# A change to a kernel

A Trainium2 kernel in raw Bass. Each change is traced through the code before it is run; then its result is given, and at the end why.

## The inputs

From the reference program:

~~~python
kernel_name = 'mk_adaln_d1_jaxref_r8_5af3c6'
_drawn_inputs = setup_inputs
def setup_inputs(seed: int=0):
    np.random.seed(seed)
    _w = jnp.asarray
    def _L0_attn_setup():
        import jax, jax.numpy as jnp
        import numpy as np
        B, T, D_MODEL, N_HEADS = (2, 256, 128, 16)
        key = jax.random.key(seed)
        ks = jax.random.split(key, 5)
        w_scale = 0.02
        return {'x': jax.random.normal(ks[0], (B, T, D_MODEL), jnp.float32), 'Wq': jax.random.normal(ks[1], (D_MODEL, D_MODEL), jnp.float32) * w_scale, 'Wk': jax.random.normal(ks[2], (D_MODEL, D_MODEL), jnp.float32) * w_scale, 'Wv': jax.random.normal(ks[3], (D_MODEL, D_MODEL), jnp.float32) * w_scale, 'Wo': jax.random.normal(ks[4], (D_MODEL, D_MODEL), jnp.float32) * w_scale}
    _L0_attn_in = _L0_attn_setup()
    def _L0_ffn_setup():
        import jax, jax.numpy as jnp
        import numpy as np
        B, S, H, E = (2, 1024, 128, 8)
        SCALE = 0.5
        key = jax.random.key(seed)
        k1, k2 = jax.random.split(key)
        x = jax.random.normal(k1, (B, S, H), dtype=jnp.float32)
        gate_w = jax.random.normal(k2, (E, H), dtype=jnp.float32) * 0.02
        coeff = SCALE * (1.0 + 0.05 * jnp.arange(E, dtype=jnp.float32))
        expert_w = coeff[:, None, None] * jnp.eye(H, dtype=jnp.float32)
        return {'x': x, 'gate_w': gate_w, 'expert_w': expert_w}
    _L0_ffn_in = _L0_ffn_setup()
    _L0_c = _w((lambda *s: np.random.randn(*s).astype(np.float32) * 0.05)(4, 128))
    _L0_wmod = _w((lambda *s: np.random.randn(*s).astype(np.float32) * 0.05)(128, 6 * 128) * 128 ** (-0.5))
    _d = {'L0_attn_x': _L0_attn_in['x'], 'L0_attn_Wq': _L0_attn_in['Wq'], 'L0_attn_Wk': _L0_attn_in['Wk'], 'L0_attn_Wv': _L0_attn_in['Wv'], 'L0_attn_Wo': _L0_attn_in['Wo'], 'L0_ffn_gate_w': _L0_ffn_in['gate_w'], 'L0_ffn_expert_w': _L0_ffn_in['expert_w'], 'L0_c': _L0_c, 'L0_wmod': _L0_wmod}
    _x0 = _d['L0_attn_x']
    _d['L0_attn_x'] = jax.random.normal(jax.random.fold_in(jax.random.key(seed), 1), (4, 512, 128), dtype=_x0.dtype)
    del _x0
    return _d
def setup_inputs(seed=0):
    import zlib
    import numpy as np
    out = dict(_drawn_inputs(seed))
    spreads = {}
    factors = {'L0_attn_Wq': 8.0,
     'L0_attn_Wk': 8.0,
     'L0_attn_Wv': 8.0,
     'L0_attn_Wo': 8.0,
     'L0_ffn_gate_w': 4.057}
    for name, (base, spread) in spreads.items():
        noise = np.random.default_rng([zlib.crc32(name.encode()), seed]).standard_normal(out[name].shape)
        drawn = base * np.exp(spread * noise) if base else spread * noise
        out[name] = jnp.asarray(drawn.astype(out[name].dtype))
    for name, factor in factors.items():
        out[name] = (out[name] * factor).astype(out[name].dtype)
    return out
~~~

## The kernel

This version passes the check below. Parts that the changes do not touch are left out, as marked.

~~~python
import concourse.bass as bass
# ... lines 2 to 8 stand in the diff
    H = 16
    DH = D // H
    E = gwT.shape[1]
    TT = T // 128
    PAIRS = H // 2
    QUADS = H // 4
    NP = B * PAIRS
# ... lines 16 to 24 stand in the diff
             [(0, 1, 384, 0), (2, 3, 128, 384)],
             [(1, 2, 256, 0)]]
# ... lines 27 to 46 stand in the diff
            b = g // 8 - ahead
            if 0 <= b < B and not (ahead == -1 and b == 0):
# ... lines 49 to 55 stand in the diff
        dve = sum(name in BY_DVE for name, _ in USES[:n])
        return dve, n - dve
    def by_dve(name, n):
        return emptied(USE[name, n] + 1)[0]
    def by_act(name, n):
        return emptied(USE[name, n] + 1)[1]
    NORMS = [("norm1", 0)]
    for g in range(LAST):
# ... lines 64 to 68 left out
    with ctx:
        def sb(name, shape, dt=f32):
            return ctx.enter_context(nc.sbuf_tensor(name, shape, dt))
        def pb(name):
            return ctx.enter_context(nc.psum_tensor(name, [128, 512], f32))
        def sem(name):
            return ctx.enter_context(nc.semaphore(name))
        wq_sb, wk_sb, wv_sb, wo_sb = (sb(n, [D, D]) for n in ("wq_sb", "wk_sb", "wv_sb", "wo_sb"))
        gw_sb = sb("gw_sb", [D, E])
        ew_in = sb("ew_in", [D, E, D])
        ew_sb = sb("ew_sb", [D, E, D])
        wmod_sb = sb("wmod_sb", [D, 6 * D])
# ... lines 81 to 87 stand in the diff
        gates = sb("gates", [D, 2, B])
        gate_sign, gate_size = sb("gate_sign", [D, 2, B]), sb("gate_size", [D, 2, B])
        x_sb = sb("x_sb", [128, B, TT, D])
        stats = sb("stats", [128, TT, 6])
        meanvar = sb("meanvar", [128, TT, 2])
        var_eps = sb("var_eps", [128, TT])
        half_bits = sb("half_bits", [128, TT], i32)
        rstd = sb("rstd", [128, TT])
        newton = sb("newton", [128, TT])
        normed = sb("normed", [128, TT, D])
        hT = sb("hT", [D, T])
        proj = sb("proj", [128, 2, T])
        rest = sb("rest", [128, 2, T])
        parts = sb("parts", [128, 2, 3, T], bf16)
        q_stack = [sb(f"q_stack{i}", [128, PAIRS * T], bf16) for i in range(2)]
        k_stack = [sb(f"k_stack{i}", [128, PAIRS * T], bf16) for i in range(2)]
        v_aug = sb("v_aug", [128, 2, TT, H, 32])
        scored = sb("scored", [128, 4, 512], bf16)
        maxima = sb("maxima", [128, 2, TT, 4])
        neg_max = sb("neg_max", [128, 2, TT, 4, 2], bf16)
        maxT = sb("maxT", [8, 2, T], bf16)
        probs = sb("probs", [128, 2, 4, PW])
        headsT = sb("headsT", [128, T])
        inv_sum = sb("inv_sum", [128, TT, 4])
        attn = sb("attn", [128, TT, D])
        attnT = sb("attnT", [D, T])
        backT = sb("backT", [D, 2, T])
        x1 = sb("x1", [128, 2, TT, D])
        h2T = sb("h2T", [D, T])
        top = sb("top", [128, TT])
        is_top = sb("is_top", [128, TT, E])
# ... lines 119 to 127 stand in the diff
        e_bank = pb("e_bank")
# ... lines 129 to 134 stand in the diff
        experts_ready = sem("experts_ready")
        silu_exp = sem("silu_exp")
        silu_done = sem("silu_done")
        mod_summed = sem("mod_summed")
        mod_copied = sem("mod_copied")
        mod_ready = sem("mod_ready")
        rsqrt_begun = sem("rsqrt_begun")
        norm_done = sem("norm_done")
# ... lines 143 to 149 stand in the diff
        a_emptied = sem("a_emptied")
        b_filled = sem("b_filled")
        b_emptied = sem("b_emptied")
        maxima_split = sem("maxima_split")
        max_rows = [sem(f"max_rows{i}") for i in range(2)]
        zeroed = sem("zeroed")
# ... lines 156 to 201 stand in the diff
                        sp.wait_ge(side_by_act, by_act(name, n))
                        for c in range(4):
                            pair = (4 * n + c) // 2 % PAIRS
# ... lines 205 to 212 stand in the diff
            sp.wait_ge(stored, 16 * B)
        @block.gpsimd
        def _(pool):
            steps = [0]
            def link(ins):
                steps[0] += 1
                ins.then_inc(pool_step, 1)
                pool.wait_ge(pool_step, steps[0])
            def norm(n, src):
                pool.wait_ge(rsqrt_begun, n + 1)
                for _ in range(3):
                    link(nc.gpsimd.tensor_tensor(newton[:, :], rstd[:, :], rstd[:, :], ALU.mult))
                    link(nc.gpsimd.tensor_tensor(newton[:, :], newton[:, :], var_eps[:, :], ALU.mult))
                    link(nc.gpsimd.tensor_scalar(newton[:, :], newton[:, :], -0.5, 1.5, ALU.mult, ALU.add))
                    link(nc.gpsimd.tensor_tensor(rstd[:, :], rstd[:, :], newton[:, :], ALU.mult))
                if n >= 1:
                    pool.wait_ge(side_filled, USE[NORMS[n - 1]] + 1)
                for t in range(TT):
                    last = nc.gpsimd.tensor_scalar(normed[:, t, :], src[:, t, :], meanvar[:, t, 0:1],
                                                   rstd[:, t:t + 1], ALU.subtract, ALU.mult)
                last.then_inc(norm_done, 1)
# ... lines 234 to 246 stand in the diff
            norms = 0
# ... lines 248 to 255 stand in the diff
            for g in range(LAST):
                for k in range(3):
                    if k == 0 and 0 <= g - LAG < NP:
                        pair = g - LAG
                        for par in range(2):
                            pool.wait_ge(b_emptied, 6 * pair + par + 1)
                            diag = probs[:, pair // 2 % 2, 2 * (pair % 2) + par, 0:512]\
                                .rearrange("p (t q) -> p t q", t=TT)
                            nc.gpsimd.affine_select(out=diag, in_=diag, compare_op=ALU.is_ge, fill=0.0, base=0,
                                                    pattern=[[0, TT], [1, 128]], channel_multiplier=-1)\
                                .then_inc(zeroed, 1)
# ... lines 267 to 272 stand in the diff
                        if name == "key":
                            split(1, b)
                        if name == "attn_back":
                            norm(norms, x1[:, b % 2, :, :])
                            norms += 1
        @block.tensor
        def _(pe):
            def fill(task):
                dve, act = emptied(USE[task])
                if dve:
                    pe.wait_ge(side_by_dve, dve)
                if act:
                    pe.wait_ge(side_by_act, act)
            def turned(dst, src, idn, n=TT):
                for t in range(n):
# ... lines 288 to 306 stand in the diff
                if name in ("query", "key", "value"):
                    pe.wait_ge(side_by_act, by_act("norm1", n))
                if name == "query":
                    last = nc.tensor.matmul(side[:, :], wq_sb[:, :], hT[:, :], start=True, stop=True)
                if name == "key":
                    last = nc.tensor.matmul(side[:, :], wk_sb[:, :], hT[:, :], start=True, stop=True)
                if name == "value":
                    for t in range(TT):
                        last = nc.tensor.matmul(side[:, 128 * t:128 * t + 128], hT[:, 128 * t:128 * t + 128],
                                                wv_sb[:, :], start=True, stop=True)
                if name == "maxima":
                    pe.wait_ge(maxima_split, n + 1)
                    last = turned(side[0:8, 0:256].bitcast(bf16),
                                  lambda t: neg_max[:, n % 2, t, :, :].rearrange("p c s -> p (c s)"), identb_sb[:, :])
                if name == "heads_back":
                    pe.wait_ge(v_emptied, n + 1)
                    last = turned(side, lambda t: headsT[:, 128 * t:128 * t + 128], ident_sb[:, :])
                if name == "attn":
                    pe.wait_ge(side_by_dve, by_dve("heads_back", QUADS * n + QUADS - 1))
                    last = turned(side, lambda t: attn[:, t, :], ident_sb[:, :])
                if name == "outproj":
                    pe.wait_ge(side_by_act, by_act("attn", n))
                    last = nc.tensor.matmul(side[:, :], wo_sb[:, :], attnT[:, :], start=True, stop=True)
                if name == "attn_back":
                    pe.wait_ge(side_by_act, by_act("outproj", n))
                    last = turned(side, lambda t: backT[:, 0, 128 * t:128 * t + 128], ident_sb[:, :])
                if name == "gate":
                    pe.wait_ge(side_by_act, by_act("norm2", n))
                    for t in range(TT):
                        last = nc.tensor.matmul(side[:, E * t:E * t + E], h2T[:, 128 * t:128 * t + 128],
                                                gw_sb[:, :], start=True, stop=True)
# ... lines 338 to 346 stand in the diff
                last.then_inc(side_filled, 1)
# ... lines 348 to 355 stand in the diff
                        pe.wait_ge(a_emptied, n - AB + 1)
                    rows = slice(64 * par, 64 * par + R_MAX)
                    for t, keys, at in ASTEP[k]:
                        q0 = pair * T + 128 * t
                        last = nc.tensor.matmul(a_bank[n % AB][:, at:at + keys], q_stack[b % 2][rows, q0:q0 + 128],
                                                k_stack[b % 2][rows, pair * T:pair * T + keys], start=True, stop=True)
                    last.then_inc(a_filled, 1)
            def pass_b(g, k):
                b, pair = divmod(g, PAIRS)
                if k == 0 and g % 2 == 0:
                    pe.wait_ge(max_rows[g // 2 % 2], 64 * (g // 4 + 1))
                for par in range(2):
                    n = 6 * g + 2 * k + par
                    if n >= BB:
                        pe.wait_ge(b_emptied, n - BB + 1)
                    rows = slice(64 * par, 64 * par + (R_END if k == 0 else R_MASK))
                    for kt, qt, cols, at in BSTEP[k]:
                        q0, k0 = pair * T + 128 * qt, pair * T + 128 * kt
# ... lines 374 to 413 stand in the diff
                if name in BY_DVE:
                    return
                act.wait_ge(side_filled, USE[name, n] + 1)
                if name == "norm1":
                    if n == 0:
                        act.wait_ge(mod_ready, 1)
                    ins = nc.scalar.activation(hT[:, :], side[:, :], ACT.Identity, bias=mod_sb[:, 0, n:n + 1],
                                               scale=mod_sb[:, 1, n:n + 1])
# ... lines 422 to 428 stand in the diff
                    act.wait_ge(v_cleared, 2)
                    if n >= 2:
                        act.wait_ge(v_filled, QUADS * (n - 1))
                    ins = nc.scalar.activation(v_aug[:, n % 2, :, :, 0:DH],
                                               side[:, :].rearrange("p (t h d) -> p t h d", t=TT, h=H), ACT.Copy)
                if name == "maxima":
                    if n >= 2:
                        act.wait_ge(max_rows[n % 2], 64 * (n // 2))
                    ins = nc.scalar.activation(maxT[:, n % 2, :], side[0:8, 0:256].bitcast(bf16), ACT.Copy)
                if name == "attn":
                    ins = nc.scalar.activation(attnT[:, :], side[:, :], ACT.Copy)
                if name == "outproj":
# ... lines 441 to 450 stand in the diff
                u = g // 2
                for par in range(2):
                    n = 6 * g + 2 * k + par
                    act.wait_ge(b_filled, n + 1)
                    if u >= 2 and g % 2 == 0 and k == 0 and par == 0:
                        act.wait_ge(v_filled, u - 1)
                    nc.scalar.activation(probs[:, u % 2, 2 * (g % 2) + par, P_AT[k]:P_AT[k] + WIDTH[k]],
                                         b_bank[n % BB][:, 0:WIDTH[k]], ACT.Exp).then_inc(b_emptied, 1)
            act.wait_ge(loaded_c, 16)
            nc.scalar.activation(c_exp[:, :], c_sb[:, :], ACT.Exp, scale=-1.0).then_inc(silu_exp, 1)
            act.wait_ge(mod_summed, 1)
            nc.scalar.activation(mod_sb[:, :, :], e_bank[:, 0:6 * B].rearrange("p (j b) -> p j b", j=6), ACT.Copy)\
                .then_inc(mod_copied, 1)
# ... lines 464 to 479 stand in the diff
        @block.vector
        def _(dve):
            steps = [0]
            def link(ins):
                steps[0] += 1
                ins.then_inc(dve_step, 1)
                dve.wait_ge(dve_step, steps[0])
            def begin_norm(n, src):
                if n >= 1:
                    dve.wait_ge(norm_done, n)
                for t in range(TT):
                    last = nc.vector.bn_stats(stats[:, t, :], src[:, t, :])
                link(last)
                for t in range(TT):
                    last = nc.vector.bn_aggr(meanvar[:, t, :], stats[:, t, :])
# ... lines 495 to 498 left out
                nc.vector.tensor_scalar(rstd[:, :].bitcast(i32), half_bits[:, :], -1.0, float(0x5F3759DF),
                                        ALU.mult, ALU.add).then_inc(rsqrt_begun, 1)
            def task(name, n):
# ... lines 502 to 504 left out
                if name == "heads_back":
                    b, quad = divmod(n, QUADS)
                    if quad == 0 and b >= 1:
                        dve.wait_ge(side_by_act, by_act("attn", b - 1))
                    got = side[:, :].rearrange("p (t c w) -> p t c w", t=TT, c=4)
                    link(nc.vector.reciprocal(inv_sum[:, :, :], got[:, :, :, DH]))
                    dst = attn[:, :, 32 * quad:32 * quad + 32].rearrange("p t (c d) -> p t c d", c=4)
                    nc.vector.tensor_tensor(dst, got[:, :, :, 0:DH],
                                            inv_sum[:, :, :].unsqueeze(3).broadcast_to([128, TT, 4, DH]),
                                            ALU.mult).then_inc(side_by_dve, 1)
                if name == "attn_back":
                    nc.vector.tensor_tensor(x1[:, n % 2, :, :], side[:, :].rearrange("p (t d) -> p t d", t=TT),
                                            x_sb[:, n, :, :], ALU.add).then_inc(side_by_dve, 1)
                if name == "gate":
                    got = side[:, 0:TT * E].rearrange("p (t e) -> p t e", t=TT)
                    link(nc.vector.reduce_max(top[:, :], got, AX.X))
                    nc.vector.tensor_tensor(is_top[:, :, :], got, top[:, :].unsqueeze(2).broadcast_to([128, TT, E]),
                                            ALU.is_equal).then_inc(side_by_dve, 1)
                    dve.wait_ge(side_by_dve, by_dve(name, n))
                    link(nc.vector.tensor_tensor(rank[:, :, :], is_top[:, :, :],
                                                 order_sb[:, :].unsqueeze(1).broadcast_to([128, TT, E]), ALU.mult))
                    link(nc.vector.reduce_max(top[:, :], rank[:, :, :], AX.X))
# ... lines 527 to 538 stand in the diff
                    nc.vector.tensor_tensor(result[:, :, :], side[:, :].rearrange("p (t d) -> p t d", t=TT),
                                            x1[:, n % 2, :, :], ALU.add).then_inc(side_by_dve, 1)
            def pass_a_max(g, k):
                u = g // 2
                for par in range(2):
                    n = 6 * g + 2 * k + par
                    c = 2 * (g % 2) + par
# ... lines 546 to 548 left out
                    for t, keys, at in ASTEP[k]:
                        last = nc.vector.tensor_tensor_reduce(
                            out=scored[:, n % 4, at:at + keys], in0=a_bank[n % AB][:, at:at + keys], in1=causal_sb[:, T - keys:T],
                            scale=1.0, scalar=-3.0e38, op0=ALU.add, op1=ALU.max,
                            accum_out=maxima[:, u % 2, t, c:c + 1])
                    last.then_inc(a_emptied, 1)
                if g % 2 == 1 and k == 2:
                    dve.wait_ge(a_emptied, 6 * (g + 1))
                    if u >= 2:
                        dve.wait_ge(side_filled, USE["maxima", u - 2] + 1)
                    hi, lo = neg_max[:, u % 2, :, :, 0], neg_max[:, u % 2, :, :, 1]
# ... lines 560 to 566 stand in the diff
            link(nc.vector.reciprocal(c_exp[:, :], c_exp[:, :]))
            nc.vector.tensor_tensor(c_silu[:, :], c_exp[:, :], c_sb[:, :], ALU.mult).then_inc(silu_done, 1)
            dve.wait_ge(mod_copied, 1)
            for i in range(2):
                nc.vector.tensor_scalar(gate_sign[:, i, :], mod_sb[:, 3 * i + 2, :], 0.0, 2.0, ALU.is_ge, ALU.mult)
                link(nc.vector.tensor_scalar(gate_size[:, i, :], mod_sb[:, 3 * i + 2, :], -1.0, None, ALU.mult))
                link(nc.vector.tensor_tensor(gate_size[:, i, :], gate_size[:, i, :], mod_sb[:, 3 * i + 2, :], ALU.max))
                link(nc.vector.tensor_scalar(gate_size[:, i, :], gate_size[:, i, :], 0.25, None, ALU.max))
                link(nc.vector.scalar_tensor_tensor(out=gates[:, i, :], in0=gate_sign[:, i, :], scalar=-1.0,
# ... lines 576 to 582 stand in the diff
                    pass_a_max(g, k)
                for name, n in tasks(g, k):
                    task(name, n)
                    if name == "attn_back":
# ... lines 587 to 593 stand in the diff
    import numpy as np
    def bf(v):
        return np.asarray(v).astype(np.dtype("bfloat16"))
    PAIRS = H // 2
    pos = bf(np.arange(T) - T // 2)
    block = np.arange(T) % 128 // 16
    qrows = bf(np.zeros((2, 13, PAIRS, T)))
    krows = bf(np.zeros((2, 15, PAIRS, T)))
    for par in range(2):
        for pair in range(PAIRS):
            left = np.float32(2.0 ** (-8.0 * (2 * pair + par + 1) / H))
            for n in range(3):
                part = bf(left)
                left = np.float32(left - np.float32(part))
                qrows[par, 2 * n, pair] = part
                qrows[par, 2 * n + 1, pair] = pos
                krows[par, 2 * n, pair] = pos
                krows[par, 2 * n + 1, pair] = -part
    krows[:, 6:8] = 1.0
    for s in range(1, 8):
        qrows[:, 5 + s, :, :] = bf(block < s)
# ... lines 615 to 626 stand in the diff
    from concourse import mybir as mb
    from concourse.bass_utils import run_bass_kernel_spmd
    feature = np.array([(2 * pair + par) * 8 + d for par in range(2) for d in range(8) for pair in range(8)])
    arrays = {
        "x": L0_attn_x,
        "wqT": L0_attn_Wq[feature].T,
        "wkT": L0_attn_Wk[feature].T,
        "wvT": L0_attn_Wv.T,
# ... lines 635 to 647 left out
~~~

## The check

Each version is built for the chip and then run in the instruction-level simulator with its race detector on. The run must end, and the outputs must be finite and agree with the reference within bounds. A version can fail by a data race, a semaphore race, a deadlock, NaN or inf, wrong values, a read of memory that it has not written, or a refusal by the build. The simulator fills memory that was never written with NaN and refuses most reads of bytes that still belong to an earlier tile.

## Change 1, to the kernel above

~~~diff
--- before.py
+++ after.py
@@ -2,7 +2,7 @@
 from concourse import mybir
 from contextlib import ExitStack
 def adaln_block(nc, x, wqT, wkT, wvT, woT, gwT, ewT, cT, wmod, qrows, krows, ident, identb, causal,
-                choose, order, out):
+                order, out):
     f32, bf16, i32 = mybir.dt.float32, mybir.dt.bfloat16, mybir.dt.int32
     ALU, ACT, AX = mybir.AluOpType, mybir.ActivationFunctionType, mybir.AxisListType
     B, T, D = x.shape
@@ -16,9 +16,10 @@
     EPS = 1e-5
     R_BIAS, R_PROD, R_MAX, R_MASK = 0, 6, 54, 56
     R_END = 63
-    QPART = [0, 0, 0, 1, 1, 2]
-    KPART = [0, 1, 2, 0, 1, 0]
-    LAG = 3
+    QPART = [0, 1, 2, 0, 1, 0]
+    KPART = [2, 1, 0, 1, 0, 0]
+    RUNS = [(0, 3), (3, 2), (5, 1)]
+    LAG = 4
     AB, BB = 3, 2
     PW = 1280
     BSTEP = [[(t, t, 128, 128 * t) for t in range(TT)],
@@ -27,20 +28,27 @@
     ASTEP = [[(3, 512, 0)], [(2, 384, 0), (0, 128, 384)], [(1, 256, 0)]]
     WIDTH = [512, 512, 256]
     P_AT = [0, 512, 1024]
-    SIDE = {(0, 2): [("gate_onehot", 2)],
-            (1, 0): [("mask0", 2)], (1, 1): [("mask1", 2)], (1, 2): [("mask2", 2)],
-            (2, 0): [("mask3", 2)], (2, 2): [("mask4", 2), ("norm1", -1)],
-            (3, 0): [("mask5", 2)], (3, 1): [("mask6", 2)], (3, 2): [("mask7", 2), ("query", -1)],
-            (4, 1): [("key", -1)], (4, 2): [("attn", 1)],
-            (5, 0): [("outproj", 1)], (5, 1): [("expert_back", 2)], (5, 2): [("attn_back", 1)],
-            (6, 2): [("norm2", 1)], (7, 0): [("value", -1)], (7, 1): [("gate", 1)]}
-    LAST = 8 * (B + 1) + 5 + 1
+    SIDE = {(0, 0): [("norm2", 2)], (0, 2): [("gate", 2)], (1, 2): [("gate_onehot", 2)],
+            (2, 0): [("norm1", -1)], (2, 2): [("query", -1)], (3, 2): [("key", -1)], (4, 2): [("value", -1)],
+            (5, 2): [("attn", 1)], (6, 0): [("outproj", 1)], (6, 2): [("attn_back", 1)],
+            (7, 0): [("expert_back", 2)]}
+    FEED = {(3, 0): 0, (3, 1): 1, (3, 2): 2, (4, 0): 3, (4, 1): 4, (4, 2): 5, (5, 0): 6, (5, 1): 7}
+    BY_POOL = [1, 4, 7]
+    LAST = 8 * (B + 1) + 7 + 1
+    VALUES = [[(0, 0, 128, 0), (1, 1, 128, 128)], [(2, 2, 128, 256), (3, 3, 128, 384)],
+              [(0, 1, 256, 512)], [(0, 3, 128, 768), (2, 3, 128, 896)], [(1, 2, 256, 1024)]]
+    def value_step(g, k):
+        u, step = divmod(3 * (g - 5) + k - 1, 6)
+        return (u, step) if 0 <= u < NP // 2 and step < len(VALUES) else None
+    def feed(g, k):
+        e, b = FEED.get((g % 8, k)), g // 8 - 2
+        return (b, e) if e is not None and 0 <= b < B else None
     def tasks(g, k):
         found = []
         if g < 0:
             return [(name, 0) for name in ("norm1", "query", "key", "value")] if k == 0 else []
-        if g % 2 == 0 and k == 0 and 0 <= g // 2 - 3 < NP // 2:
-            found.append(("heads_back", g // 2 - 3))
+        if g % 2 == 1 and k == 1 and 0 <= (g - 7) // 2 < NP // 2:
+            found.append(("heads_back", (g - 7) // 2))
         if g % 2 == 0 and k == 1 and 0 <= g // 2 - 1 < NP // 2:
             found.append(("maxima", g // 2 - 1))
         for name, ahead in SIDE.get((g % 8, k), []):
@@ -49,7 +57,7 @@
                 found.append((name, b))
         return found
     PLACES = [(-1, 0)] + [(g, k) for g in range(LAST) for k in range(3)]
-    BY_DVE = {"heads_back", "attn_back", "gate", "expert_back"} | {f"mask{e}" for e in range(E)}
+    BY_DVE = {"heads_back", "attn_back", "gate", "expert_back"}
     USES = [t for p in PLACES for t in tasks(*p)]
     USE = {t: n for n, t in enumerate(USES)}
     def emptied(n):
@@ -81,7 +89,6 @@
         ident_sb = sb("ident_sb", [128, 128])
         identb_sb = sb("identb_sb", [128, 128], bf16)
         causal_sb = sb("causal_sb", [128, 512])
-        choose_sb = sb("choose_sb", [E, E, 128], bf16)
         order_sb = sb("order_sb", [128, E])
         c_sb, c_exp, c_silu = sb("c_sb", [D, B]), sb("c_exp", [D, B]), sb("c_silu", [D, B])
         mod_sb = sb("mod_sb", [D, 6, B])
@@ -119,9 +126,11 @@
         rank = sb("rank", [128, TT, E])
         onehot = sb("onehot", [128, TT, E], bf16)
         onehotT = sb("onehotT", [E, T], bf16)
-        masked = sb("masked", [D, 2, T])
+        chosen = sb("chosen", [128, E, T], bf16)
+        masked = sb("masked", [D, 4, T])
         result = sb("result", [128, TT, D])
-        scratch = nc.dram_tensor("parts_scratch", [B, 2, 3, 128, T], bf16).ap()
+        scratch = nc.dram_tensor("parts_scratch", [B, 2, 2, 3, 64, T], bf16).ap()
+        onehot_dram = nc.dram_tensor("onehot_scratch", [B, E, T], bf16).ap()
         a_bank = [pb(f"a_bank{i}") for i in range(AB)]
         b_bank = [pb(f"b_bank{i}") for i in range(BB)]
         v_bank = pb("v_bank")
@@ -129,6 +138,9 @@
         side = pb("side")
         loaded_x = sem("loaded_x")
         loaded_c = sem("loaded_c")
+        loaded_mod = sem("loaded_mod")
+        loaded_attn = sem("loaded_attn")
+        loaded_causal = sem("loaded_causal")
         loaded_w = sem("loaded_w")
         loaded_rows = sem("loaded_rows")
         v_cleared = sem("v_cleared")
@@ -143,7 +155,7 @@
         side_filled = sem("side_filled")
         side_by_dve = sem("side_by_dve")
         side_by_act = sem("side_by_act")
-        parts_done = sem("parts_done")
+        parts_done = [sem(f"parts_done{i}") for i in range(2)]
         parts_stored = [sem(f"parts_stored{i}") for i in range(2)]
         stacked = [sem(f"stacked{i}") for i in range(2)]
         a_filled = sem("a_filled")
@@ -156,46 +168,64 @@
         v_filled = sem("v_filled")
         v_emptied = sem("v_emptied")
         onehot_ready = sem("onehot_ready")
+        onehot_stored = sem("onehot_stored")
+        chosen_ready = sem("chosen_ready")
+        masked_by_dve = sem("masked_by_dve")
+        masked_by_pool = sem("masked_by_pool")
         experts_fed = sem("experts_fed")
         e_emptied = sem("e_emptied")
         stored = sem("stored")
         dve_step = sem("dve_step")
         pool_step = sem("pool_step")
-        LOADED_W = 16 * 13
+        LOADED_ATTN, LOADED_W = 16 * 4, 16 * 6
         block = ctx.enter_context(nc.Block())
+        def masked_count(b, e):
+            mine = [i for i in range(E) if (i in BY_POOL) == (e in BY_POOL)]
+            n = len(mine) * b + mine.index(e)
+            return (masked_by_pool if e in BY_POOL else masked_by_dve), n + 1, n % 2 + 2 * (e in BY_POOL)
+        def fed_before(b, e):
+            mine = [i for i in range(E) if (i in BY_POOL) == (e in BY_POOL)]
+            n = len(mine) * b + mine.index(e) - 2
+            return 0 if n < 0 else E * (n // len(mine)) + mine[n % len(mine)] + 1
         @block.sync
         def _(sp):
+            sp.dma_start(x_sb[:, 0, :, :], x[0].rearrange("(t p) d -> p t d", p=128)).then_inc(loaded_x, 16)
             sp.dma_start(c_sb[:, :], cT).then_inc(loaded_c, 16)
-            for t in range(TT):
-                sp.dma_start(x_sb[:, 0, t, :], x[0, 128 * t:128 * t + 128, :]).then_inc(loaded_x, 16)
-            for dst, src in ((wmod_sb[:, :], wmod), (ident_sb[:, :], ident), (wq_sb[:, :], wqT),
-                             (wk_sb[:, :], wkT), (wv_sb[:, :], wvT), (causal_sb[:, :], causal),
-                             (identb_sb[:, :], identb), (ew_in[:, :, :], ewT), (wo_sb[:, :], woT),
-                             (gw_sb[:, :], gwT), (choose_sb[:, :, :], choose), (order_sb[:, :], order)):
-                sp.dma_start(dst, src).then_inc(loaded_w, 16)
-            for i in range(2):
+            sp.dma_start(wmod_sb[:, :], wmod).then_inc(loaded_mod, 16)
+            for dst, src in ((ident_sb[:, :], ident), (wq_sb[:, :], wqT), (wk_sb[:, :], wkT), (wv_sb[:, :], wvT)):
+                sp.dma_start(dst, src).then_inc(loaded_attn, 16)
+            def rows(i):
                 for par in range(2):
                     at = 64 * par
                     sp.dma_start(q_stack[i][at:at + R_PROD, :], qrows[par, 0:R_PROD, :]).then_inc(loaded_rows, 16)
                     sp.dma_start(k_stack[i][at:at + R_PROD, :], krows[par, 0:R_PROD, :]).then_inc(loaded_rows, 16)
                     sp.dma_start(k_stack[i][at + R_MAX:at + R_END, :], krows[par, R_PROD:, :]).then_inc(loaded_rows, 16)
                     sp.dma_start(q_stack[i][at + R_MASK:at + R_END, :], qrows[par, R_PROD:, :]).then_inc(loaded_rows, 16)
-                if i == 0:
-                    sp.dma_start(x_sb[:, 1:B, :, :], x[1:B].rearrange("b (t p) d -> p b t d", p=128)).then_inc(loaded_w, 16)
-            def stack(b):
-                for s, st in ((0, q_stack[b % 2]), (1, k_stack[b % 2])):
-                    sp.wait_ge(parts_done, 2 * b + s + 1)
-                    for n in range(3):
-                        sp.dma_start(scratch[b, s, n], parts[:, s, n, :]).then_inc(parts_stored[s], 16)
-                    if b >= 2 and s == 0:
-                        sp.wait_ge(b_filled, 3 * PAIRS * 2 * (b - 1))
-                    sp.wait_ge(parts_stored[s], 48 * (b + 1))
-                    for n, part in enumerate(KPART if s else QPART):
-                        for par in range(2):
-                            at = 64 * par + R_PROD + DH * n
-                            src = scratch[b, s, part, 64 * par:64 * par + 64, :]
-                            sp.dma_start(st[at:at + DH, :], src.rearrange("(d j) t -> d (j t)", d=DH))\
-                              .then_inc(stacked[b % 2], 16)
+            def stack(b, s):
+                st = (q_stack if s == 0 else k_stack)[b % 2]
+                sp.wait_ge(parts_done[s], b + 1)
+                for par in range(2):
+                    sp.dma_start(scratch[b, s, par].rearrange("n p t -> p n t"),
+                                 parts[64 * par:64 * par + 64, s, :, :]).then_inc(parts_stored[s], 16)
+                if b >= 2:
+                    sp.wait_ge(b_filled, 3 * PAIRS * 2 * (b - 1))
+                sp.wait_ge(parts_stored[s], 32 * (b + 1))
+                for first, n in RUNS:
+                    for par in range(2):
+                        at = 64 * par + R_PROD + DH * first
+                        have = (2 - KPART[first]) if s else QPART[first]
+                        src = scratch[b, s, par, have:have + n]
+                        sp.dma_start(st[at:at + DH * n, :], src.rearrange("n (d j) t -> (n d) (j t)", d=DH))\
+                          .then_inc(stacked[b % 2], 16)
+            sp.dma_start(causal_sb[:, :], causal).then_inc(loaded_causal, 16)
+            rows(0)
+            stack(0, 0)
+            stack(0, 1)
+            for dst, src in ((identb_sb[:, :], identb), (ew_in[:, :, :], ewT), (wo_sb[:, :], woT),
+                             (gw_sb[:, :], gwT), (order_sb[:, :], order),
+                             (x_sb[:, 1:B, :, :], x[1:B].rearrange("b (t p) d -> p b t d", p=128))):
+                sp.dma_start(dst, src).then_inc(loaded_w, 16)
+            rows(1)
             for g, k in PLACES:
                 for name, n in tasks(g, k):
                     if name == "maxima":
@@ -205,8 +235,17 @@
                             at = 64 * (c % 2) + R_MAX
                             dst = q_stack[n // QUADS % 2][at:at + 2, pair * T:(pair + 1) * T]
                             sp.dma_start(dst, maxT[2 * c:2 * c + 2, n % 2, :]).then_inc(max_rows[n % 2], 16)
-                    if name == "key":
-                        stack(n)
+                    if name in ("query", "key") and g >= 0:
+                        stack(n, int(name == "key"))
+                    if name == "gate_onehot":
+                        sp.wait_ge(side_by_act, by_act(name, n))
+                        sp.dma_start(onehot_dram[n], onehotT[:, :]).then_inc(onehot_stored, 16)
+                        sp.wait_ge(onehot_stored, 16 * (n + 1))
+                        if n >= 1:
+                            sp.wait_ge(masked_by_dve, masked_count(n - 1, 6)[1])
+                            sp.wait_ge(masked_by_pool, masked_count(n - 1, 7)[1])
+                        sp.dma_start(chosen[:, :, :], onehot_dram[n].rearrange("e t -> (e t)").partition_broadcast(128))\
+                          .then_inc(chosen_ready, 16)
                     if name == "expert_back":
                         sp.wait_ge(side_by_dve, by_dve(name, n))
                         sp.dma_start(out[n].rearrange("(t p) d -> p t d", p=128), result[:, :, :]).then_inc(stored, 16)
@@ -234,13 +273,12 @@
             def split(s, b):
                 pool.wait_ge(side_by_act, by_act("key" if s else "query", b))
                 if b >= 1:
-                    pool.wait_ge(parts_stored[s], 48 * b)
-                part = parts[:, s, :, :]
-                link(nc.gpsimd.tensor_scalar(part[:, 0, :], proj[:, s, :], 1.0, None, ALU.mult))
-                link(nc.gpsimd.tensor_tensor(rest[:, s, :], proj[:, s, :], part[:, 0, :], ALU.subtract))
-                link(nc.gpsimd.tensor_scalar(part[:, 1, :], rest[:, s, :], 1.0, None, ALU.mult))
-                nc.gpsimd.tensor_tensor(part[:, 2, :], rest[:, s, :], part[:, 1, :], ALU.subtract)\
-                    .then_inc(parts_done, 1)
+                    pool.wait_ge(parts_stored[s], 32 * b)
+                part = [parts[:, s, 2 - n if s else n, :] for n in range(3)]
+                link(nc.gpsimd.tensor_scalar(part[0], proj[:, s, :], 1.0, None, ALU.mult))
+                link(nc.gpsimd.tensor_tensor(rest[:, s, :], proj[:, s, :], part[0], ALU.subtract))
+                link(nc.gpsimd.tensor_scalar(part[1], rest[:, s, :], 1.0, None, ALU.mult))
+                nc.gpsimd.tensor_tensor(part[2], rest[:, s, :], part[1], ALU.subtract).then_inc(parts_done[s], 1)
             nc.gpsimd.memset(v_aug[:, :, :, :, :], 0.0).then_inc(v_cleared, 1)
             pool.wait_ge(v_cleared, 1)
             nc.gpsimd.memset(v_aug[:, :, :, :, DH:DH + 1], 1.0).then_inc(v_cleared, 1)
@@ -248,8 +286,8 @@
             norm(norms, x_sb[:, 0, :, :])
             norms += 1
             split(0, 0)
-            split(1, 0)
             pool.wait_ge(loaded_w, LOADED_W)
+            pool.wait_ge(loaded_attn, LOADED_ATTN)
             nc.gpsimd.tensor_tensor(ew_sb[:, :, :], ew_in[:, :, :],
                                     ident_sb[:, :].unsqueeze(1).broadcast_to([128, E, 128]), ALU.add)\
                 .then_inc(experts_ready, 1)
@@ -267,6 +305,15 @@
                     if g % 8 == 0 and k == 1 and g // 8 + 1 < B:
                         norm(norms, x_sb[:, g // 8 + 1, :, :])
                         norms += 1
+                    if feed(g, k) and feed(g, k)[1] in BY_POOL:
+                        b, e = feed(g, k)
+                        count, value, at = masked_count(b, e)
+                        pool.wait_ge(chosen_ready, 16 * (b + 1))
+                        pool.wait_ge(side_by_act, by_act("norm2", b))
+                        if fed_before(b, e):
+                            pool.wait_ge(experts_fed, fed_before(b, e))
+                        nc.gpsimd.tensor_tensor(masked[:, at, :], h2T[:, :], chosen[:, e, :], ALU.mult)\
+                            .then_inc(masked_by_pool, 1)
                     for name, b in tasks(g, k):
                         if name == "query":
                             split(0, b)
@@ -288,19 +335,18 @@
                     last = nc.tensor.transpose(dst[:, 128 * t:128 * t + 128], src(t), idn)
                 return last
             def feed_expert(e, b):
-                pe.wait_ge(side_by_dve, by_dve(f"mask{e}", b))
+                count, value, at = masked_count(b, e)
+                pe.wait_ge(count, value)
                 if e == 0:
                     pe.wait_ge(experts_ready, 1)
                     if b >= 1:
                         pe.wait_ge(e_emptied, b)
-                nc.tensor.matmul(e_bank[:, :], ew_sb[:, e, :], masked[:, e % 2, :], start=(e == 0),
+                nc.tensor.matmul(e_bank[:, :], ew_sb[:, e, :], masked[:, at, :], start=(e == 0),
                                  stop=(e == E - 1)).then_inc(experts_fed, 1)
             def task(name, n):
-                if name.startswith("mask"):
-                    e = int(name[4:])
-                    if e >= 1:
-                        feed_expert(e - 1, n)
                 fill((name, n))
+                if (name, n) == ("gate", 0) or (name, n) == ("maxima", 0):
+                    pe.wait_ge(loaded_w, LOADED_W)
                 if name == "norm1" or name == "norm2":
                     pe.wait_ge(norm_done, NORMS.index((name, n)) + 1)
                     last = turned(side, lambda t: normed[:, t, :], ident_sb[:, :])
@@ -338,9 +384,6 @@
                 if name == "gate_onehot":
                     pe.wait_ge(onehot_ready, n + 1)
                     last = turned(side[0:E, 0:256].bitcast(bf16), lambda t: onehot[:, t, :], identb_sb[:, :])
-                if name.startswith("mask"):
-                    pe.wait_ge(side_by_act, by_act("gate_onehot", n))
-                    last = nc.tensor.matmul(side[:, :], choose_sb[:, e, :], onehotT[:, :], start=True, stop=True)
                 if name == "expert_back":
                     pe.wait_ge(e_emptied, n + 1)
                     last = turned(side, lambda t: backT[:, 1, 128 * t:128 * t + 128], ident_sb[:, :])
@@ -348,8 +391,8 @@
             def pass_a(g, k):
                 b, pair = divmod(g, PAIRS)
                 if pair == 0 and k == 0:
-                    pe.wait_ge(stacked[b % 2], 16 * 24 * (b // 2 + 1))
-                    pe.wait_ge(loaded_rows, 16 * 16)
+                    pe.wait_ge(stacked[b % 2], 16 * 12 * (b // 2 + 1))
+                    pe.wait_ge(loaded_rows, 16 * 16 if b else 16 * 8)
                 for par in range(2):
                     n = 6 * g + 2 * k + par
                     if n >= AB:
@@ -374,40 +417,44 @@
                         last = nc.tensor.matmul(b_bank[n % BB][:, at:at + cols], k_stack[b % 2][rows, k0:k0 + 128],
                                                 q_stack[b % 2][rows, q0:q0 + cols], start=True, stop=True)
                     last.then_inc(b_filled, 1)
-            def values(u):
+            def values(u, step):
                 b, quad = divmod(u, QUADS)
-                pe.wait_ge(b_emptied, 12 * (u + 1))
-                pe.wait_ge(zeroed, 4 * (u + 1))
-                pe.wait_ge(side_by_act, by_act("value", b))
-                if u >= 1:
-                    pe.wait_ge(v_emptied, u)
-                for s in range(3):
-                    for kt, qt, cols, at in BSTEP[s]:
-                        for c in range(4):
-                            last = nc.tensor.matmul(v_bank[32 * c:32 * c + 32, 128 * qt:128 * qt + cols],
-                                                    v_aug[:, b % 2, kt, 4 * quad + c, :],
-                                                    probs[:, u % 2, c, P_AT[s] + at:P_AT[s] + at + cols],
-                                                    start=(s == 0 and kt == 0), stop=(s == 2),
-                                                    tile_position=(0, 32 * c))
-                last.then_inc(v_filled, 1)
-            pe.wait_ge(loaded_w, LOADED_W)
+                if step == 0:
+                    pe.wait_ge(zeroed, 4 * (u + 1))
+                    pe.wait_ge(side_by_act, by_act("value", b))
+                    if u >= 1:
+                        pe.wait_ge(v_emptied, u)
+                if step == 2:
+                    pe.wait_ge(b_emptied, 12 * (u + 1))
+                for kt, qt, cols, at in VALUES[step]:
+                    for c in range(4):
+                        last = nc.tensor.matmul(v_bank[32 * c:32 * c + 32, 128 * qt:128 * qt + cols],
+                                                v_aug[:, b % 2, kt, 4 * quad + c, :],
+                                                probs[:, u % 2, c, at:at + cols],
+                                                start=(step == 0 and kt == 0), stop=(step == len(VALUES) - 1),
+                                                tile_position=(0, 32 * c))
+                if step == len(VALUES) - 1:
+                    last.then_inc(v_filled, 1)
+            pe.wait_ge(loaded_mod, 16)
             pe.wait_ge(silu_done, 1)
             for j in range(6):
                 last = nc.tensor.matmul(e_bank[:, B * j:B * j + B], wmod_sb[:, D * j:D * j + D], c_silu[:, :],
                                         start=True, stop=True)
             last.then_inc(mod_summed, 1)
+            pe.wait_ge(loaded_attn, LOADED_ATTN)
             for g, k in PLACES:
                 here = tasks(g, k)
                 if 0 <= g < NP:
                     pass_a(g, k)
-                if k == 1 and g % 2 == 1 and 0 <= (g - 5) // 2 < NP // 2:
-                    values((g - 5) // 2)
+                if value_step(g, k):
+                    values(*value_step(g, k))
                 if 0 <= g - LAG < NP:
                     pass_b(g - LAG, k)
                 for name, n in here:
                     task(name, n)
-                    if name == f"mask{E - 1}":
-                        feed_expert(E - 1, n)
+                if feed(g, k):
+                    b, e = feed(g, k)
+                    feed_expert(e, b)
         @block.scalar
         def _(act):
             def task(name, n):
@@ -422,7 +469,7 @@
                 if name in ("query", "key"):
                     s = int(name == "key")
                     if n >= 1:
-                        act.wait_ge(parts_done, 2 * (n - 1) + s + 1)
+                        act.wait_ge(parts_done[s], n)
                     ins = nc.scalar.activation(proj[:, s, :], side[:, :], ACT.Copy,
                                                scale=1.0 if s else float(DH) ** -0.5)
                 if name == "value":
@@ -441,10 +488,12 @@
                     ins = nc.scalar.activation(backT[:, 0, :], side[:, :], ACT.Copy, scale=gates[:, 0, n:n + 1])
                 if name == "norm2":
                     if n >= 1:
-                        act.wait_ge(side_by_dve, by_dve(f"mask{E - 1}", n - 1))
+                        act.wait_ge(experts_fed, E * n)
                     ins = nc.scalar.activation(h2T[:, :], side[:, :], ACT.Identity, bias=mod_sb[:, 3, n:n + 1],
                                                scale=mod_sb[:, 4, n:n + 1])
                 if name == "gate_onehot":
+                    if n >= 1:
+                        act.wait_ge(onehot_stored, 16 * n)
                     ins = nc.scalar.activation(onehotT[:, :], side[0:E, 0:256].bitcast(bf16), ACT.Copy)
                 ins.then_inc(side_by_act, 1)
             def exps(g, k):
@@ -464,16 +513,16 @@
             for g, k in PLACES:
                 if 0 <= g - LAG < NP:
                     exps(g - LAG, k)
-                if k == 1 and g % 2 == 1 and 0 <= (g - 5) // 2 < NP // 2:
-                    u = (g - 5) // 2
+                if value_step(g, k) and value_step(g, k)[1] == len(VALUES) - 1:
+                    u = value_step(g, k)[0]
                     act.wait_ge(v_filled, u + 1)
                     if u >= 1:
                         act.wait_ge(side_by_dve, by_dve("heads_back", u - 1))
                     nc.scalar.activation(headsT[:, :], v_bank[:, :], ACT.Copy).then_inc(v_emptied, 1)
                 for name, n in tasks(g, k):
                     task(name, n)
-                if (g % 8, k) == (4, 0) and 0 <= g // 8 - 2 < B:
-                    b = g // 8 - 2
+                if feed(g, k) and feed(g, k)[1] == E - 1:
+                    b = feed(g, k)[0]
                     act.wait_ge(experts_fed, E * (b + 1))
                     nc.scalar.activation(backT[:, 1, :], e_bank[:, :], ACT.Copy, scale=gates[:, 1, b:b + 1])\
                         .then_inc(e_emptied, 1)
@@ -527,12 +576,6 @@
                     nc.vector.tensor_tensor(onehot[:, :, :], rank[:, :, :],
                                             top[:, :].unsqueeze(2).broadcast_to([128, TT, E]), ALU.is_equal)\
                         .then_inc(onehot_ready, 1)
-                if name.startswith("mask"):
-                    e = int(name[4:])
-                    if E * n + e >= 2:
-                        dve.wait_ge(experts_fed, E * n + e - 1)
-                    nc.vector.tensor_tensor(masked[:, e % 2, :], side[:, :], h2T[:, :], ALU.mult)\
-                        .then_inc(side_by_dve, 1)
                 if name == "expert_back":
                     if n >= 1:
                         dve.wait_ge(stored, 16 * n)
@@ -560,7 +603,7 @@
                     link(nc.vector.tensor_scalar(hi, maxima[:, u % 2, :, :], -1.0, None, ALU.mult))
                     nc.vector.scalar_tensor_tensor(out=lo, in0=maxima[:, u % 2, :, :], scalar=-1.0, in1=hi,
                                                    op0=ALU.mult, op1=ALU.subtract).then_inc(maxima_split, 1)
-            dve.wait_ge(loaded_x, 16 * TT)
+            dve.wait_ge(loaded_x, 16)
             begin_norm(0, x_sb[:, 0, :, :])
             dve.wait_ge(silu_exp, 1)
             link(nc.vector.tensor_scalar(c_exp[:, :], c_exp[:, :], 1.0, None, ALU.add))
@@ -576,7 +619,13 @@
                                                     in1=gate_size[:, i, :], op0=ALU.add, op1=ALU.mult))
                 last = nc.vector.tensor_scalar(mod_sb[:, 3 * i + 1, :], mod_sb[:, 3 * i + 1, :], 1.0, None, ALU.add)
             last.then_inc(mod_ready, 1)
-            dve.wait_ge(loaded_w, LOADED_W)
+            dve.wait_ge(side_by_act, by_act("key", 0))
+            link(nc.vector.tensor_copy(parts[:, 1, 2, :], proj[:, 1, :]))
+            link(nc.vector.tensor_tensor(rest[:, 1, :], proj[:, 1, :], parts[:, 1, 2, :], ALU.subtract))
+            link(nc.vector.tensor_copy(parts[:, 1, 1, :], rest[:, 1, :]))
+            nc.vector.tensor_tensor(parts[:, 1, 0, :], rest[:, 1, :], parts[:, 1, 1, :], ALU.subtract)\
+                .then_inc(parts_done[1], 1)
+            dve.wait_ge(loaded_causal, 16)
             norms = 1
             for g, k in PLACES:
                 if 0 <= g < NP:
@@ -587,7 +636,17 @@
                         dve.wait_ge(side_by_dve, by_dve(name, n))
                         begin_norm(norms, x1[:, n % 2, :, :])
                         norms += 1
+                if feed(g, k) and feed(g, k)[1] not in BY_POOL:
+                    b, e = feed(g, k)
+                    count, value, at = masked_count(b, e)
+                    dve.wait_ge(chosen_ready, 16 * (b + 1))
+                    dve.wait_ge(side_by_act, by_act("norm2", b))
+                    if fed_before(b, e):
+                        dve.wait_ge(experts_fed, fed_before(b, e))
+                    nc.vector.tensor_tensor(masked[:, at, :], h2T[:, :], chosen[:, e, :], ALU.mult)\
+                        .then_inc(masked_by_dve, 1)
                 if g >= 0 and g % 8 == 0 and k == 0 and g // 8 + 1 < B:
+                    dve.wait_ge(loaded_w, LOADED_W)
                     begin_norm(norms, x_sb[:, g // 8 + 1, :, :])
                     norms += 1
 def constants(B=4, T=512, H=16, E=8):
@@ -615,12 +674,9 @@
         krows[:, 7 + s, :, :] = bf(np.where(block == s, -16384.0, 0.0))
     causal = np.zeros((128, T), np.float32)
     causal[:, T - 128:] = np.where(np.arange(128)[None, :] > np.arange(128)[:, None], -1e30, 0.0)
-    choose = bf(np.zeros((E, E, 128)))
-    for e in range(E):
-        choose[e, e, :] = 1.0
     return {"qrows": qrows.reshape(2, 13, -1), "krows": krows.reshape(2, 15, -1),
             "ident": np.eye(128, dtype=np.float32), "identb": bf(np.eye(128)), "causal": causal,
-            "choose": choose, "order": np.tile(np.arange(E, 0, -1, dtype=np.float32), (128, 1))}
+            "order": np.tile(np.arange(E, 0, -1, dtype=np.float32), (128, 1))}
 def kernel(L0_attn_x, L0_attn_Wq, L0_attn_Wk, L0_attn_Wv, L0_attn_Wo, L0_ffn_gate_w, L0_ffn_expert_w, L0_c, L0_wmod):
     import numpy as np
     import concourse.bacc as bacc
~~~

### Trace

1. Hunks in order.
   - `choose` goes.
   - QPART and KPART are reordered, RUNS is new, and LAG goes from 3 to 4.
   - SIDE, FEED, BY_POOL, VALUES, `value_step` and `feed` are set, and LAST becomes 48.
   - Masks leave `side`. `chosen` and a 4-slot `masked` appear, with DRAM `scratch` reshaped and `onehot_dram` added.
   - New load semaphores appear, and `parts_done` becomes two.
   - SP's load order, `rows(i)` and `stack(b, s)` are rewritten. SP also gets the one-hot store and broadcast.
   - Pool's `split` stores the key parts reversed, and Pool makes some masks.
   - PE: `feed_expert`, load waits and five-step `values`.
   - ACT: matching waits.
   - DVE: the first key split, masks and load waits.

2. Are the bf16 products still the same six? Q/K pairs are (0,2),(1,1),(2,0),(0,1),(1,0),(0,0). For K, slot i holds part 2-i, through `parts[:, s, 2 - n if s else n, :]`. Run (0,3) has `have` = 0 and gives parts 2,1,0. Run (3,2) has `have` = 1 and gives 1,0. Run (5,1) has `have` = 2 and gives 0. DVE's split for batch 0 writes slots 2, 1, 0 in the same sense. Rows run from 6 to 6+48=54=R_MAX, so the layout holds.

3. DRAM scratch. Each s stores two DMAs, 32 per batch, and `sp.wait_ge(parts_stored[s], 32 * (b + 1))` takes the full count. Source `(n d) (j t)` has n stride 64T and d stride 8T with 8 values of d, so it merges. The count of stacked DMAs is 2·3·2=12, which matches `16 * 12 * (b // 2 + 1)`. Batch b+2's stacking waits for `b_filled` of batch b, behind PE's wait on `stacked`. Closed.

4. `parts_done[1]` is raised by DVE once and then by Pool. Can Pool's increment meet SP's first wait? Pool's split(1,1) waits for `parts_stored[1]` at 32, which SP's stores raise only after SP passed `parts_done[1]` at 1. ACT's wait of 1 precedes its key 1 evacuation, which Pool needs. Ordered.

5. Values. Unit u's step 0 is at g=2u+5, k=1; step 4 is at g=2u+6, k=2; `heads_back` is at g=2u+7, k=1. Steps 0 and 1 read probs columns 0..511, covered by `zeroed` 4(u+1), itself behind the k=0 exps. Step 2 waits for `b_emptied` 12(u+1); its pass_b was issued at g=2u+5, k=2. The 384-column block at 512 is split into 256 and 128, then (2,3) at 896 and (1,2) at 1024. `start` falls only on the first matmul of each quadrant; the others find clear bits and overwrite, as the Trainium skill's PSUM page gives it. ACT's wait at value n (g=8n-4, k=2) needs unit 4n-5, whose step 4 PE issues at the same place before the task. No cycle.

6. Masks. DVE owns 0,2,3,5,6 in slots 0/1, and Pool owns 1,4,7 in slots 2/3. For DVE e=3, b=0, `fed_before` is 1, so slot 0's reader is done. For Pool e=7, b=0 it is 2. `chosen` is rewritten after counts 5n and 3n. h2T is rewritten after `experts_fed` at 8n, which follows every mask. `onehotT` waits on `onehot_stored` 16n. These close.

7. SP blocking. `stack(b, 0)` at g=8(b-1)+2 waits for `b_filled` 48(b-1), reached by PE at g=8(b-1)+3, k=2. PE there needs `chosen_ready`, issued by SP at (1,2) earlier, and max rows issued at g=8(b-1), k=1. SP therefore does not block what it waits for. The last `expert_back` is at g=47, inside LAST.

8. Loads split by semaphore. `loaded_attn` has 4 DMAs and is waited at 64; `loaded_w` has 6 and is waited at 96; `loaded_mod`, `loaded_causal`, `loaded_c` and `loaded_x` have one each. `identb_sb` and `wo_sb` are read after the `("maxima", 0)` wait, and `order_sb` after DVE's LOADED_W wait. All take full totals.

9. `loaded_rows` differs. `rows(0)` issues 8 DMAs (128) and `rows(1)` 8 more on the same semaphore. PE waits `16 * 16 if b else 16 * 8`. Does something hold `rows(1)` until `rows(0)` has landed? Between them SP waits on `parts_done[0]`, `parts_stored[0]`, `parts_done[1]` and `parts_stored[1]`. None depends on `loaded_rows`. The six weight DMAs carry no wait either. So no wait on `loaded_rows` orders `rows(1)` after `rows(0)`, and by the counts PE's 128 can be made of 7 DMAs from the first set and one from the second. The before version waited only for all 256.

10. Could queue order rescue it? All sixteen are issued by SP, but the Trainium skill's DMA page states that completion is not FIFO per issuing engine, and that two in-flight DMAs on one semaphore can fill an earlier threshold. PE's other wait, `stacked[0]` at 192, counts only the DMAs that write rows 6 to 53. Rows 0 to 5, and k's 54 and up, that pass_a of batch 0 reads are counted on `loaded_rows`, by the 128. The suspicion stands.

11. Remaining places. The broadcast into `chosen` has a [128, 8, 512] destination against a [128, 4096] source: equal counts, different shapes. The Trainium skill does not say whether the builder objects, so this stays a lesser doubt. SBUF grows by about 10 KiB to roughly 171 KiB, well inside 208. The PSUM bank count stays at eight.

12. Weighing. Arithmetic, slots and waits for progress hold. The fault found is the partial wait of 128 on `loaded_rows` with unordered later increments, at PE's first pass_a. A detector that orders DMAs of one queue would let it through, which is the main doubt. The forecast is a semaphore race.

Verdict before the run: it fails with a semaphore race (chance of passing: 37 in 100).

### Result

The version failed with a semaphore race.

~~~text
SemaphoreRace: SP (I-94) increments semaphore 106:loaded_rows from 128 to 144 and is not ordered after PE (I-790)'s wait for it >= 128, which can be met by SP (I-60) (incremented it to 16), SP (I-61) (incremented it to 32), SP (I-62) (incremented it to 48), SP (I-63) (incremented it to 64), SP (I-64) (incremented it to 80), SP (I-65) (incremented it to 96), SP (I-66) (incremented it to 112), SP (I-67) (incremented it to 128) and also by SP (I-61) (incremented it to 32), SP (I-62) (incremented it to 48), SP (I-63) (incremented it to 64), SP (I-64) (incremented it to 80), SP (I-65) (incremented it to 96), SP (I-66) (incremented it to 112), SP (I-67) (incremented it to 128) and this update: on hardware the wait may pass after either.
~~~

## Trying a fix

Step 9 found this fault: SP (I-94), the first DMA of `rows(1)`, can stand in for one of `rows(0)`'s I-60 to I-67 at PE (I-790)'s wait for 128 on `loaded_rows`. The repair is to order the second set after all of the first; one SP wait does.

~~~diff
--- before.py
+++ after.py
@@ -226,4 +226,5 @@
                              (x_sb[:, 1:B, :, :], x[1:B].rearrange("b (t p) d -> p b t d", p=128))):
                 sp.dma_start(dst, src).then_inc(loaded_w, 16)
+            sp.wait_ge(loaded_rows, 16 * 8)
             rows(1)
             for g, k in PLACES:
~~~

`rows(0)` alone raises `loaded_rows` to 128, so the new SP wait cannot starve, and every later increment follows those that PE's first wait counts. The 256 wait still takes the full total. No memory or semaphore is added. `parts_stored`, `max_rows`, `stacked` and `chosen_ready` have their next increments ordered by earlier waits. The main risk is a second fault in the large change, in values or masks, hidden by this early race. Chance of passing: 85 in 100.

The patched version passed the check.

The run confirms that the wait before `rows(1)` ends the race and that the race hid no second fault that the check finds; the patched version was not run on a chip. It cures the fault: PE's early wait for 128 stays, and every DMA of `rows(1)` now follows the eight that it counts. It adds one SP wait before `rows(1)`. One semaphore per set, waited by `b % 2`, would need no such wait.

## Why change 1 failed

The message names an increment that PE's wait for 128 does not count, SP (I-94)'s, which is ordered neither after that wait nor after all the increments that the wait counts. Such an increment is safe when it is ordered after the wait, or after all the increments that the wait counted. Before the change PE waited for all sixteen DMAs, so no subset could satisfy it.

The Trainium skill's DMA page says completion is not FIFO per issuing engine, and that DMAs in flight on one semaphore can fill a threshold early. Not run on a chip.

The trace in hindsight. The forecast before the first run was right, and steps 9 and 10 decided it.

Step 5 is false in one detail: of the value matmuls without `start`, only (1,1), (2,2) and (3,3) find clear bits and overwrite. Those of the last three steps find the bits set and add, as the sum needs. Step 10 is false in one detail: `pass_a` does not read k's rows 54 and up, because its `rows` end at `64 * par + R_MAX`, which is row 54 exclusive; `pass_b` reads them. The fault, the wait for 128, does not turn on it.

Step 11's doubt about the broadcast shapes is settled: the same lines passed the check in the patched version. Step 12's doubt, that a detector might order DMAs of one queue, is settled by the message for the increments of these DMAs.

To carry over. When a wait accepts part of a semaphore's total, check that every increment that it does not count is ordered after that wait, or after all the increments that it counts; issue order on one queue does not order completions.
